# A change to a kernel

A Trainium2 kernel in Tile for eight cores. Each change is traced through the code before it is run; then its result is given, and at the end why.

## The inputs

From the reference program:

~~~python
kernel_name = 'mk_vit_tower_d1_tok_img768_r4_1944f4'
~~~

The reference program's inputs, by name, type and shape, before any split over the cores:

~~~text
x: bfloat16 [32, 3, 96, 96]
L0_tok_ln1_g: bfloat16 [768]
L0_tok_ln1_b: bfloat16 [768]
L0_tok_Wl: bfloat16 [768, 192]
L0_tok_bl: bfloat16 [192]
L0_tok_ln2_g: bfloat16 [192]
L0_tok_ln2_b: bfloat16 [192]
L0_attn_W_qkv: bfloat16 [192, 576]
L0_attn_b_qkv: bfloat16 [576]
L0_attn_W_out: bfloat16 [192, 192]
L0_attn_b_out: bfloat16 [192]
L0_ffn_w_router: bfloat16 [192, 8]
L0_ffn_wi: bfloat16 [8, 192, 768]
L0_ffn_wo: bfloat16 [8, 768, 192]
~~~

## The kernel

This version passes the check below.

~~~python
import ml_dtypes
import numpy as np
from concourse import mybir
from concourse.libnrt import PhysicalAddress, get_dma_mask_from_physical, logical_to_physical_core_id
BF = mybir.dt.bfloat16
F32 = mybir.dt.float32
ACT = mybir.ActivationFunctionType
ALU = mybir.AluOpType
AX = mybir.AxisListType
EPS = 1e-5
NEG = -30000.0
def input_shard_spec():
    return {"x": (("core_a", "core_b", "hbm"), None, None, None)}
class Consts:
    def __init__(self):
        self.cols, self.at, self.n = [], {}, 0
    def add(self, name, a):
        full = np.zeros((128, a.shape[1]), np.float32)
        full[: a.shape[0]] = a
        self.at[name] = (self.n, a.shape[0], a.shape[1])
        self.n += a.shape[1]
        self.cols.append(full)
    def array(self):
        return np.concatenate(self.cols, axis=1)
def make_consts():
    c = Consts()
    c.add("ident", np.eye(128))
    a = np.zeros((100, 36))
    pos = np.zeros((100, 72))
    for i in range(2):
        for q in range(36):
            a[64 * i + q, q + 1 :] = NEG
            pos[64 * i + q, 36 * i + q] = 1
    c.add("aneg", a)
    c.add("aneg3", np.concatenate([np.tile(a, (1, 3)), np.zeros((100, 20))], axis=1))
    c.add("pos", pos)
    sel = np.zeros((24, 8, 128))
    for g in range(8):
        for j in range(3):
            sel[3 * g + j, g, 36 * j : 36 * j + 36] = -1
    c.add("sel", sel.reshape(24, 1024))
    o = np.zeros((108, 2, 128))
    for p in range(108):
        j = p // 36
        for par in range(2):
            o[p, par, 48 * par + 16 * j : 48 * par + 16 * j + 16] = 1
    c.add("oblk", o.reshape(108, 256))
    c.add("tri", np.triu(np.ones((72, 72))))
    c.add("trs", np.triu(np.ones((72, 72)), 1))
    c.add("ones", np.ones((128, 96)))
    c.add("iota", np.tile(np.repeat(np.arange(1, 46), 8), (72, 1)))
    return c
def kernel(tc, ins, outs):
    nc = tc.nc
    out = outs[0]
    C = make_consts()
    cdram = nc.inline_tensor(C.array().astype(ml_dtypes.bfloat16), "cbf")
    km = np.zeros((128, 3), np.float32)
    for p in range(112):
        if p % 64 < 48:
            km[p, (p % 64) // 16] = 1
    fdram = nc.inline_tensor(np.concatenate([np.eye(128, dtype=np.float32), km], axis=1), "cf32")
    V, A, G, T, SP = nc.vector, nc.scalar, nc.gpsimd, nc.tensor, nc.sync
    with (
        tc.sbuf_pool(name="w", bufs=1) as wp,
        tc.psum_pool(name="ps", bufs=1) as pp,
    ):
        nbank = [0]
        def bank(i, shape, dt=F32):
            nbank[0] += 1
            return pp.tile(shape, dt, tag=f"b{i}", name=f"ps{nbank[0]}")
        def sb(shape, dt, name):
            return wp.tile(shape, dt, name=name)
        E = mybir.EngineType
        region = tc.manual_schedule(engines={E.PE, E.Activation, E.DVE, E.Pool})
        region.__enter__()
        xt = sb([112, 24, 96], BF, "xt")
        wg = sb([112, 8, 194], BF, "wg")
        fil = sb([128, 512], BF, "fil")
        selt = sb([16, 80], BF, "selt")
        V.memset(selt[:], 0.0)
        V.memset(fil[:].bitcast(F32), 0.0)
        V.memset(xt[32:64].bitcast(F32), 0.0)
        V.memset(wg[32:64].bitcast(F32), 0.0)
        def warm(b, n, cols=512):
            f = bank(b, [128, 512])
            for _ in range(n):
                T.matmul(f[:, 0:cols], fil[:, 0:128], fil[:, 0:cols], start=True, stop=True)
        x = ins["x"]
        Wl = ins["L0_tok_Wl"]
        wl = sb([48, 16, 192], BF, "wl")
        gb = sb([16, 2, 48], BF, "gb")
        wl_src = Wl[:, :].rearrange("(p k c) e -> c p k e", c=3, k=16)
        xv = x[:, :, :, :].rearrange("b c (hp p1) w -> c p1 b hp w", p1=16)
        def ldx(eng, c, b):
            eng.dma_start(out=xt[16 * c : 16 * c + 16, 6 * b : 6 * b + 6, :], in_=xv[c, :, b])
        def ldw(eng, c):
            eng.dma_start(out=wl[16 * c : 16 * c + 16], in_=wl_src[c])
        A.preload_act_table_set("natural_log_exp_and_others")
        G.dma_start(out=gb[:, 0], in_=ins["L0_tok_ln1_g"][:].rearrange("(p k) -> p k", p=16))
        G.affine_select(
            out=selt[:],
            in_=selt[:],
            compare_op=ALU.not_equal,
            fill=1.0,
            base=32,
            pattern=[[-1, 80]],
            channel_multiplier=1,
        )
        for c in range(3):
            ldw(SP, c)
        ldx(G, 0, 0)
        ldx(G, 1, 0)
        G.dma_start(out=gb[:, 1], in_=ins["L0_tok_ln1_b"][:].rearrange("(p k) -> p k", p=16))
        for c, b in ((2, 0), (2, 1), (0, 1), (2, 2), (0, 2), (0, 3), (2, 3)):
            ldx(SP, c, b)
        for c, b in ((1, 1), (1, 2), (1, 3)):
            ldx(G, c, b)
        bl = sb([1, 192], BF, "bl")
        g2 = sb([72, 192], BF, "g2")
        b2 = sb([72, 192], BF, "b2")
        G.dma_start(out=bl[:], in_=ins["L0_tok_bl"][:].rearrange("(o d) -> o d", o=1))
        cb = sb([128, C.n], BF, "cb")
        wr = sb([96, 2, 8], BF, "wr")
        cf = sb([128, 131], F32, "cf")
        wq = sb([97, 2, 576], BF, "wq")
        wo_ = sb([97, 2, 192], BF, "wout")
        SP.dma_start(out=wr[:], in_=ins["L0_ffn_w_router"][:, :].rearrange("(k p) c -> p k c", k=2))
        SP.dma_start(out=wo_[0:96], in_=ins["L0_attn_W_out"][:, :].rearrange("(k p) c -> p k c", k=2))
        SP.dma_start(out=cb[:], in_=cdram[:, :])
        SP.dma_start(out=wq[0:96], in_=ins["L0_attn_W_qkv"][:, :].rearrange("(k p) c -> p k c", k=2))
        SP.dma_start(out=cf[:], in_=fdram[:, :])
        G.dma_start(out=wo_[96:97, 1, :], in_=ins["L0_attn_b_out"][:].rearrange("(o d) -> o d", o=1))
        G.dma_start(out=g2[:], in_=ins["L0_tok_ln2_g"][:].partition_broadcast(72))
        G.dma_start(out=b2[:], in_=ins["L0_tok_ln2_b"][:].partition_broadcast(72))
        G.dma_start(out=wq[96:97, 1, :], in_=ins["L0_attn_b_qkv"][:].rearrange("(o d) -> o d", o=1))
        wi = sb([96, 8, 2, 768], BF, "wi")
        wo = sb([128, 8, 3, 2, 192], BF, "wo")
        for e in range(0, 8, 2):
            SP.dma_start(
                out=wi[:, e : e + 2].rearrange("p e k f -> p (e k) f"),
                in_=ins["L0_ffn_wi"][e : e + 2, :, :].rearrange("e (k p) f -> p (e k) f", k=2),
            )
        for e in range(0, 8, 2):
            SP.dma_start(
                out=wo[:, e : e + 2].rearrange("p e k s d -> p (e k) (s d)"),
                in_=ins["L0_ffn_wo"][e : e + 2, :, :].rearrange("e (k p s) d -> p (e k) (s d)", k=3, s=2),
            )
        def K(name):
            o, r, n = C.at[name]
            return cb[0:r, o : o + n]
        ident = K("ident")
        aneg, aneg3, pos = K("aneg"), K("aneg3"), K("pos")
        sel = K("sel").rearrange("p (g m) -> p g m", g=8)
        oblk = K("oblk").rearrange("p (a b) -> p a b", a=2)
        tri, trs = K("tri"), K("trs")
        o72 = K("ones")[0:72, 0:72]
        iota = K("iota").rearrange("p (c e) -> p c e", e=8)
        identf = cf[:, 0:128]
        kmask = cf[0:128, 128:131]
        eps = sb([128, 1], F32, "eps")
        V.memset(eps[:], EPS)
        on = sb([112, 96], BF, "on")
        V.memset(on[:], 1.0)
        V.memset(wg[0:48, :, 192:193], 1.0)
        V.memset(wg[64:112, :, 192:193], 1.0)
        xnT = sb([97, 2, 144], BF, "xnT")
        aT = sb([97, 2, 144], BF, "aT")
        xz = sb([97, 2, 3, 4, 128], BF, "xz")
        vblk = [sb([108, 2, 2, 2, 128], BF, f"vblk{pr}") for pr in range(2)]
        kb = [sb([128, 4, 128], BF, f"kb{hh}") for hh in range(2)]
        wqk = sb([97, 2, 2, 2, 128], BF, "wqk")
        wkm = sb([97, 2, 512], BF, "wkm")
        Gt = sb([72, 2, 8, 64], BF, "Gt")
        eo = sb([128, 4, 192], BF, "eo")
        ht = sb([128, 8, 6, 64], BF, "ht")
        every = sb([72, 7, 2, 192], BF, "every")
        def sm(name, shape, dt=F32):
            return wp.tile(shape, dt, name=name)
        def rstd_of(name, var_ap, shape):
            ln, r = sm(name + "l", shape), sm(name + "r", shape)
            A.activation(ln[:], var_ap, ACT.Ln, bias=eps[0:72])
            A.activation(r[:], ln[:], ACT.Exp, scale=-0.5)
            return r
        warm(7, 5)
        gp = bank(0, [48, 16])
        gq = bank(4, [48, 16])
        gbk = gb[:].rearrange("p g (k c) -> p g k c", c=3)
        def spread(dst, which):
            for c in range(3):
                T.matmul(dst[:], selt[:, 32 - 16 * c : 80 - 16 * c], gbk[:, which, :, c], start=(c == 0), stop=(c == 2))
        gs = sb([48, 16], F32, "gs")
        b1s = sb([48, 16], BF, "b1s")
        spread(gp, 0)
        V.tensor_copy(gs[:], gp[:])
        warm(7, 3)
        spread(gq, 1)
        for k in range(8):
            if k == 4:
                V.tensor_copy(b1s[:], gq[:])
            for s in range(2):
                o = wg[64 * s : 64 * s + 48, k, 0:192]
                i, g = wl[:, 8 * s + k], gs[:, 8 * s + k : 8 * s + k + 1]
                who = "VAVVAVVVAVVAVVAV"[2 * k + s]
                if who == "V":
                    V.tensor_scalar(o, i, g, None, ALU.mult)
                else:
                    A.activation(o, i, ACT.Copy, scale=g)
        Bp, cp_ = bank(1, [72, 192]), bank(3, [72, 192])
        for k in range(16):
            T.matmul(Bp[:], b1s[:, k : k + 1].to_broadcast([48, 72]), wl[:, k], start=(k == 0), stop=False)
        T.matmul(Bp[:], on[0:1, 0:72], bl[:], start=False, stop=True)
        for k in range(8):
            T.matmul(cp_[:], on[:, 0:72], wg[:, k, 0:192], start=(k == 0), stop=(k == 7))
        for hf in range(2):
            V.tensor_copy(xt[64:112, 12 * hf : 12 * hf + 12, 0:88], xt[0:48, 12 * hf : 12 * hf + 12, 8:96])
        xw = xt[:].rearrange("p r (w k) -> p (r w) k", k=16)
        y = [bank(i, [72, 193]) for i in (2, 6)]
        e2 = bank(0, [72, 2])
        Br, cs = sb([72, 192], F32, "Br"), sb([72, 192], F32, "cs")
        xsq, xs2 = [], []
        for t in range(2):
            xsq.append(sb([112, 72, 8], F32, f"xsq{t}"))
            xs2.append(sb([112, 72], BF, f"xs2{t}"))
            A.activation(xsq[t][:], xw[:, t::2, 0:8], ACT.Square)
        A.copy(cs[:], cp_[:])
        A.copy(Br[:], Bp[:])
        def y_of(t, ks):
            for k in ks:
                T.matmul(y[t][:], xw[:, t::2, k], wg[:, k, 0:193], start=(k == 0), stop=(k == 7))
        def e2_of(t):
            T.matmul(e2[:, t : t + 1], xs2[t][:], on[:, 0:1], start=True, stop=True)
        def red(t):
            with nc.allow_low_precision("partial sums of squares feed a bf16 matmul"):
                V.tensor_reduce(xs2[t][:], xsq[t][:], AX.X, ALU.add)
        def per_t(name, shape, dt=F32):
            return [sb(shape, dt, f"{name}{t}") for t in range(2)]
        nmu, msq, var = per_t("nmu", [72, 1]), per_t("msq", [72, 1]), per_t("var", [72, 1])
        z, yy, u, h, hc = (per_t(n, [72, 192]) for n in ("z", "yy", "u", "h", "hc"))
        lnt, r1, r2, r3w = per_t("lnt", [72, 3]), per_t("r1", [72, 1]), per_t("r2", [72, 1]), per_t("r3w", [72, 96])
        st2, st3 = per_t("st2", [72, 6]), per_t("st3", [72, 6])
        mv2, mv3 = per_t("mv2", [72, 2]), per_t("mv3", [72, 2])
        def nmu_of(t):
            V.tensor_scalar(nmu[t][:], y[t][:, 192:193], -1.0 / 768, None, ALU.mult)
        def msq_of(t):
            V.scalar_tensor_tensor(msq[t][:], y[t][:, 192:193], -1.0 / 768, nmu[t][:], ALU.mult, ALU.mult)
        def mom(t):
            nmu_of(t)
            msq_of(t)
        def var_of(t):
            V.scalar_tensor_tensor(var[t][:], e2[:, t : t + 1], 1.0 / 768, msq[t][:], ALU.mult, ALU.subtract)
            A.activation(lnt[t][:, 0:1], var[t][:], ACT.Ln, bias=eps[0:72])
            A.activation(r1[t][:], lnt[t][:, 0:1], ACT.Exp, scale=-0.5)
        def z_of(t):
            V.scalar_tensor_tensor(z[t][:], cs[:], nmu[t][:], y[t][:, 0:192], ALU.mult, ALU.add)
        def yy_of(t):
            V.scalar_tensor_tensor(yy[t][:], z[t][:], r1[t][:], Br[:], ALU.mult, ALU.add)
        def ln2(t):
            V.bn_stats(st2[t][:], yy[t][:])
        def ln2b(t):
            V.bn_aggr(mv2[t][:], st2[t][:])
            A.activation(lnt[t][:, 1:2], mv2[t][:, 1:2], ACT.Ln, bias=eps[0:72])
            A.activation(r2[t][:], lnt[t][:, 1:2], ACT.Exp, scale=-0.5)
        def u_of(t):
            V.scalar_tensor_tensor(u[t][:], yy[t][:], mv2[t][:, 0:1], g2[:], ALU.subtract, ALU.mult)
        def h_of(t):
            V.scalar_tensor_tensor(h[t][:], u[t][:], r2[t][:], b2[:], ALU.mult, ALU.add)
        def ln3(t):
            V.bn_stats(st3[t][:], h[t][:])
        def ln3b(t):
            V.bn_aggr(mv3[t][:], st3[t][:])
            A.activation(lnt[t][:, 2:3], mv3[t][:, 1:2], ACT.Ln, bias=eps[0:72])
            A.activation(r3w[t][:], lnt[t][:, 2:3].to_broadcast([72, 96]), ACT.Exp, scale=-0.5)
        def hc_of(t):
            V.tensor_scalar(hc[t][:], h[t][:], mv3[t][:, 0:1], None, ALU.subtract)
        wrs = bank(5, [96, 8])
        woT = bank(4, [96, 2, 2, 98], BF)
        wrc = sb([96, 2, 8], F32, "wrc")
        wrp = sb([96, 2, 2, 8], BF, "wrp")
        woTs = sb([96, 2, 2, 98], BF, "woTs")
        wrss = sb([96, 8], F32, "wrss")
        y_of(0, range(8))
        red(0)
        mom(0)
        z_of(0)
        y_of(1, range(4))
        e2_of(0)
        var_of(0)
        y_of(1, range(4, 8))
        red(1)
        for kc in range(2):
            T.matmul(wrs[:], on[0:96, :], wr[:, kc], start=(kc == 0), stop=(kc == 1))
        for dh in range(2):
            for kc in range(2):
                r = 96 + kc
                T.transpose(woT[:, dh, kc, 0:r], wo_[0:r, kc, 96 * dh : 96 * dh + 96], ident[0:r, 0:r])
        A.copy(wrss[:], wrs[:])
        e2_of(1)
        nmu_of(1)
        yy_of(0)
        msq_of(1)
        z_of(1)
        var_of(1)
        A.copy(woTs[:, :, 0, 0:96], woT[:, :, 0, 0:96])
        A.copy(woTs[:, :, 1, 0:97], woT[:, :, 1, 0:97])
        warm(7, 13)
        G.memset(xnT[96:97, 1, :], 1.0)
        G.memset(aT[96:97, 1, :], 1.0)
        for hh in range(2):
            G.memset(kb[hh][:].bitcast(F32), 0.0)
        G.tensor_scalar(wrss[:], wrss[:], 1.0 / 192, None, ALU.mult)
        G.tensor_tensor(
            out=wrc[:], in0=wr[:], in1=wrss[:].unsqueeze(1).to_broadcast([96, 2, 8]), op=ALU.subtract
        )
        G.tensor_copy(wrp[:, :, 0], wrc[:])
        G.tensor_tensor(out=wrp[:, :, 1], in0=wrc[:], in1=wrp[:, :, 0], op=ALU.subtract)
        for pr in range(2):
            G.memset(vblk[pr][:].bitcast(F32), 0.0)
        G.memset(xz[:].bitcast(F32), 0.0)
        for j in range(3):
            G.memset(xz[96:97, 1, j, :, 36 * j : 36 * j + 36], 1.0)
        G.memset(wqk[:].bitcast(F32), 0.0)
        G.memset(wkm[:].bitcast(F32), 0.0)
        for kc in range(2):
            r = 96 + kc
            src = wq[0:r, kc, 288:384].rearrange("p (a j c) -> p a j c", a=2, j=3)
            for a in range(2):
                dst = wkm[0:r, kc, 64 * a : 64 * a + 432].rearrange("p (j x) -> p j x", x=144)[:, :, 0:16]
                G.tensor_copy(dst, src[:, a])
            for qk in range(2):
                src = wq[0:r, kc, 192 * qk : 192 * qk + 192].rearrange("p (h a c) -> p h a c", h=2, a=2)
                dst = wqk[0:r, kc, qk].rearrange("p h (a c) -> p h a c", a=2)[:, :, :, 0:48]
                if qk == 0:
                    G.tensor_scalar(dst, src, 0.25, None, ALU.mult)
                else:
                    G.tensor_copy(dst, src)
        ln2(0)
        ln2b(0)
        u_of(0)
        yy_of(1)
        ln2(1)
        h_of(0)
        ln2b(1)
        ln3(0)
        u_of(1)
        ln3b(0)
        h_of(1)
        hc_of(0)
        ln3(1)
        wrf = sb([97, 2, 2, 8], F32, "wrf")
        wor = sb([97, 2, 2, 8], BF, "wor")
        S = [bank(1 + par, [100, 2, 2, 3, 36]) for par in range(2)]
        for par in range(2):
            T.matmul(
                S[par][:].rearrange("p h t j k -> p (h t j) k"),
                ident[0:100, 0:100],
                aneg.unsqueeze(1).to_broadcast([100, 12, 36]),
                start=True,
                stop=True,
            )
        warm(7, 2)
        htp = [bank((0, 4)[t], [96, 3, 72]) for t in range(2)]
        hT = per_t("hT", [96, 2, 72])
        def to_T(t):
            for kc in range(2):
                T.transpose(htp[t][:, kc], hc[t][:, 96 * kc : 96 * kc + 96], identf[0:72, 0:72])
        def to_xnT(t):
            T.matmul(htp[t][:, 2], r3w[t][:], identf[0:72, 0:72], start=True, stop=True)
            V.tensor_tensor(
                out=xnT[0:96, :, t::2],
                in0=hT[t][:],
                in1=htp[t][:, 2].unsqueeze(1).to_broadcast([96, 2, 72]),
                op=ALU.mult,
            )
        to_T(0)
        A.copy(hT[0][:], htp[0][:, 0:2])
        ln3b(1)
        hc_of(1)
        to_xnT(0)
        to_T(1)
        A.copy(hT[1][:], htp[1][:, 0:2])
        warm(7, 1)
        to_xnT(1)
        for j in range(3):
            G.tensor_copy(
                xz[0:96, :, j, :, 36 * j : 36 * j + 36],
                xnT[0:96].rearrange("p c (i q) -> p c i q", i=4),
            )
        qs = [sb([128, 144], BF, f"qs{hh}") for hh in range(2)]
        kp, kq = bank(7, [128, 144]), bank(6, [128, 3, 144])
        qp = [bank((3, 0)[hh], [128, 144]) for hh in range(2)]
        xnr = [xnT[0 : 96 + kc, kc] for kc in range(2)]
        def proj(dst, w):
            for kc in range(2):
                T.matmul(dst, w(kc, 96 + kc), xnr[kc], start=(kc == 0), stop=(kc == 1))
        proj(kp[:], lambda kc, r: wqk[0:r, kc, 1, 0])
        V.tensor_tensor(
            out=kb[0][:, :, 0:108].rearrange("p i (j k) -> p i j k", j=3),
            in0=kp[:].rearrange("p (i k) -> p i k", i=4).unsqueeze(2).to_broadcast([128, 4, 3, 36]),
            in1=kmask.unsqueeze(1).unsqueeze(3).to_broadcast([128, 4, 3, 36]),
            op=ALU.mult,
        )
        proj(qp[0][:], lambda kc, r: wqk[0:r, kc, 0, 0])
        A.copy(qs[0][:], qp[0][:])
        for j in range(3):
            proj(kq[:, j], lambda kc, r: wkm[0:r, kc, 128 * j : 128 * j + 128])
        A.copy(
            kb[1][:, :, 0:108].rearrange("p i (j k) -> p i j k", j=3),
            kq[:].rearrange("p j (i k) -> p i j k", i=4),
        )
        proj(qp[1][:], lambda kc, r: wqk[0:r, kc, 0, 1])
        V.tensor_copy(qs[1][:], qp[1][:])
        op = [bank((5, 4)[t], [72, 192]) for t in range(2)]
        for t in range(2):
            T.matmul(op[t][:], identf[0:72, 0:72], h[t][:], start=True, stop=True)
        mx = sb([100, 2, 2, 2, 3], BF, "mx")
        def s_of(hh):
            for im in range(4):
                for par in range(2):
                    t, i, b = im // 2, im % 2, 64 * par
                    T.matmul(
                        S[par][64 * i : 64 * i + 36, hh, t],
                        qs[hh][b : b + 48, 36 * im : 36 * im + 36],
                        kb[hh][b : b + 48, im, 0:108],
                        start=False,
                        stop=True,
                        skip_group_check=True,
                    )
            for par in range(2):
                V.tensor_reduce(mx[:, par, :, hh], S[par][:, hh], AX.X, ALU.max)
        s_of(0)
        s_of(1)
        wrr = bank(7, [97, 2, 2, 8])
        for kc in range(2):
            r = 96 + kc
            for dh in range(2):
                T.matmul(
                    wrr[0:r, kc], woTs[:, dh, kc, 0:r], wrp[:, dh], start=(dh == 0), stop=(dh == 1)
                )
        A.copy(wrf[0:96, 0], wrr[0:96, 0])
        A.copy(wrf[0:97, 1], wrr[0:97, 1])
        for kc in range(2):
            r = 96 + kc
            G.tensor_tensor(out=wrf[0:r, kc, 0], in0=wrf[0:r, kc, 0], in1=wrf[0:r, kc, 1], op=ALU.add)
            G.tensor_copy(wor[0:r, kc, 0], wrf[0:r, kc, 0])
            G.tensor_tensor(out=wor[0:r, kc, 1], in0=wrf[0:r, kc, 0], in1=wor[0:r, kc, 0], op=ALU.subtract)
        st_ = [bank((3, 6)[par], [128, 2, 4, 36]) for par in range(2)]
        for par in range(2):
            T.matmul(
                st_[par][:].rearrange("p h (t i) q -> p (h t) (i q)", t=2),
                aneg3,
                pos.unsqueeze(1).to_broadcast([100, 4, 72]),
                start=True,
                stop=True,
            )
        for hh in range(2):
            for im in range(4):
                for par in range(2):
                    b = 64 * par
                    T.matmul(
                        st_[par][:, hh, im],
                        kb[hh][b : b + 48, im],
                        qs[hh][b : b + 48, 36 * im : 36 * im + 36],
                        start=False,
                        stop=True,
                        skip_group_check=True,
                    )
        vps = [bank((7, 0)[pr], [128, 2, 4, 3, 16]) for pr in range(2)]
        def v_of(im):
            for j in range(3):
                for kc in range(2):
                    r = 96 + kc
                    T.matmul(
                        vps[im // 2][:, im % 2, :, j],
                        xz[0:r, kc, j, im],
                        wq[0:r, kc, 384:576].rearrange("p (g j d) -> p g j d", g=4, j=3)[:, :, j],
                        start=(kc == 0),
                        stop=(kc == 1),
                    )
        def v_out(pr, eng):
            for par in range(2):
                base = vblk[pr][:].rearrange("p i h a c -> p (i h) (a c)")
                eng(
                    base[:, :, 176 * par : 176 * par + 48],
                    vps[pr][0:108].rearrange("p i (h a) j d -> p (i h) a (j d)", h=2)[:, :, par],
                )
        v_of(0)
        v_of(1)
        v_out(0, A.copy)
        mxT = sb([24, 100], BF, "mxT")
        tp = bank(1, [24, 100], BF)
        T.transpose(tp[:], mx[:].rearrange("p a t h j -> p (a t h j)"), ident[0:100, 0:100])
        V.tensor_copy(mxT[:], tp[:])
        v_of(2)
        v_of(3)
        v_out(1, V.tensor_copy)
        pT = [sb([128, 2, 4, 36], BF, f"pT{par}") for par in range(2)]
        for hh in range(2):
            for par in range(2):
                for t in range(2):
                    for i in range(2):
                        T.matmul(
                            st_[par][:, hh, 2 * t + i],
                            sel[:, 4 * par + 2 * t + hh],
                            mxT[:, 64 * i : 64 * i + 36],
                            start=False,
                            stop=True,
                            skip_group_check=True,
                        )
                A.activation(pT[par][:, hh], st_[par][:, hh], ACT.Exp)
        dn, av = bank(2, [128, 2, 144]), bank(1, [128, 2, 144])
        ld, rd = per_t("ld", [96, 144]), per_t("rd", [96, 144])
        for hh in range(2):
            for par in range(2):
                T.matmul(
                    dn[:, hh],
                    oblk[:, par],
                    pT[par][0:108, hh].rearrange("p i q -> p (i q)"),
                    start=(par == 0),
                    stop=(par == 1),
                )
            A.activation(ld[hh][:], dn[0:96, hh], ACT.Ln)
        for hh in range(2):
            A.activation(rd[hh][:], ld[hh][:], ACT.Exp, scale=-1.0)
        for hh in range(2):
            for im in range(4):
                for par in range(2):
                    T.matmul(
                        av[:, hh, 36 * im : 36 * im + 36],
                        vblk[im // 2][:, im % 2, hh, par],
                        pT[par][0:108, hh, im],
                        start=(par == 0),
                        stop=(par == 1),
                    )
            V.tensor_tensor(out=aT[0:96, hh], in0=av[0:96, hh], in1=rd[hh][:], op=ALU.mult)
        raw = bank(3, [72, 2, 8])
        T.matmul(raw[:], fil[0:72, 0:72], fil[0:72, 0:16], start=True, stop=True)
        for t in range(2):
            for kc in range(2):
                T.matmul(
                    raw[:, t], hT[t][:, kc], wrc[:, kc], start=False, stop=True, skip_group_check=True
                )
        warm(7, 3)
        def logit(hh):
            r = 96 + hh
            for t in range(2):
                for pt in range(2):
                    T.matmul(
                        raw[:, t],
                        aT[0:r, hh, t::2],
                        wor[0:r, hh, pt],
                        start=False,
                        stop=True,
                        skip_group_check=True,
                    )
        def oproj(hh):
            r = 96 + hh
            for t in range(2):
                T.matmul(
                    op[t][:], aT[0:r, hh, t::2], wo_[0:r, hh], start=False, stop=True, skip_group_check=True
                )
        logit(0)
        oproj(0)
        logit(1)
        oproj(1)
        warm(7, 1)
        xn2 = per_t("xn2", [72, 192], BF)
        top = sb([72, 2, 8], F32, "top")
        M = sb([72, 2, 2, 8], BF, "M")
        st4, mv4 = sm("st4", [72, 2, 6]), sm("mv4", [72, 2, 2])
        for t in range(2):
            V.max(top[:, t], raw[:, t])
        V.tensor_tensor(
            out=M[:],
            in0=raw[:].unsqueeze(2).to_broadcast([72, 2, 2, 8]),
            in1=top[:, :, 0:2].unsqueeze(3).to_broadcast([72, 2, 2, 8]),
            op=ALU.is_equal,
        )
        for t in range(2):
            V.bn_stats(st4[:, t], op[t][:])
        for t in range(2):
            V.bn_aggr(mv4[:, t], st4[:, t])
        r4 = rstd_of("r4", mv4[:, :, 1], [72, 2])
        pb = bank(6, [72, 2, 2, 8])
        T.matmul(
            pb[:].rearrange("p t k e -> p t (k e)"),
            tri,
            M[:, 0].rearrange("p k e -> p (k e)").unsqueeze(1).to_broadcast([72, 2, 16]),
            start=True,
            stop=True,
        )
        T.matmul(pb[:, 0], trs, M[:, 1], start=False, stop=True, skip_group_check=True)
        T.matmul(pb[:, 1], tri, M[:, 1], start=False, stop=True, skip_group_check=True)
        for t in range(2):
            T.matmul(
                pb[:, :, 1],
                o72,
                M[:, t, 0].unsqueeze(1).to_broadcast([72, 2, 8]),
                start=False,
                stop=True,
                skip_group_check=True,
            )
        warm(7, 5)
        D = per_t("D", [72, 45, 8], BF)
        G.memset(Gt[:].bitcast(F32), 0.0)
        G.memset(ht[:].bitcast(F32), 0.0)
        G.memset(every[:].bitcast(F32), 0.0)
        pm = sb([72, 2, 2, 8], F32, "pm")
        pf = sb([72, 2, 8], BF, "pf")
        V.tensor_tensor(out=pm[:], in0=pb[:], in1=M[:], op=ALU.mult)
        V.tensor_tensor(out=pf[:], in0=pm[:, :, 0], in1=pm[:, :, 1], op=ALU.add)
        nb, nm = sm("nb", [72, 2]), sm("nm", [72, 2])
        for t in range(2):
            V.tensor_tensor(
                out=D[t][:],
                in0=iota,
                in1=pf[:, t].unsqueeze(1).to_broadcast([72, 45, 8]),
                op=ALU.is_equal,
            )
        V.scalar_tensor_tensor(nb[:], mv4[:, :, 0], -1.0, r4[:], ALU.mult, ALU.mult)
        A.activation(xn2[1][:], op[1][:], ACT.Identity, bias=nb[:, 1:2], scale=r4[:, 1:2])
        V.tensor_scalar(xn2[0][:], op[0][:], mv4[:, 0, 0:1], r4[:, 0:1], ALU.subtract, ALU.mult)
        V.scalar_tensor_tensor(nm[:], top[:, :, 0], -1.0, r4[:], ALU.mult, ALU.mult)
        ein = sb([96, 2, 8, 45], BF, "ein")
        eps_ = [bank((0, 6)[kc], [96, 45, 8]) for kc in range(2)]
        for t in range(2):
            for kc in range(2):
                T.matmul(
                    eps_[kc][:], xn2[t][:, 96 * kc : 96 * kc + 96], D[t][:], start=(t == 0), stop=(t == 1)
                )
        warm(7, 1)
        ex, den = sb([72, 2, 8], F32, "ex"), sm("den", [72, 2])
        for t in range(2):
            A.activation(
                ex[:, t],
                raw[:, t],
                ACT.Exp,
                bias=nm[:, t : t + 1],
                scale=r4[:, t : t + 1],
                accum_out=den[:, t : t + 1],
            )
        for eh in range(2):
            for kc in range(2):
                (V.tensor_copy if kc else A.copy)(
                    ein[:, kc, 4 * eh : 4 * eh + 4],
                    eps_[kc][:].rearrange("p c e -> p e c")[:, 4 * eh : 4 * eh + 4],
                )
        rden = sm("rden", [72, 2])
        V.reciprocal(rden[:], den[:])
        gate = sb([72, 2, 8], BF, "gate")
        V.tensor_tensor(out=gate[:], in0=ex[:], in1=rden[:].unsqueeze(2).to_broadcast([72, 2, 8]), op=ALU.mult)
        for t in range(2):
            G.tensor_tensor(
                out=Gt[:, t, :, 0:45],
                in0=D[t][:].rearrange("p c e -> p e c"),
                in1=gate[:, t].unsqueeze(2).to_broadcast([72, 8, 45]),
                op=ALU.mult,
            )
        cT = sb([128, 4, 2, 72], BF, "cT")
        for e in range(8):
            hp = bank((1, 2, 3, 7)[e % 4], [128, 6, 45])
            for f in range(6):
                kk, s = f // 2, f % 2
                for kc in range(2):
                    T.matmul(
                        hp[:, f],
                        wi[:, e, kc, 256 * kk + s : 256 * kk + 256 : 2],
                        ein[:, kc, e],
                        start=(kc == 0),
                        stop=(kc == 1),
                    )
            if e % 2:
                V.tensor_scalar(ht[:, e, :, 0:45], hp[:], 0.0, None, ALU.max)
            else:
                A.activation(ht[:, e, :, 0:45], hp[:], ACT.Relu)
        cp = bank(0, [128, 4, 2, 72], BF)
        for pr in range(4):
            for t in range(2):
                T.transpose(
                    cp[:, pr, t], Gt[:, t, 2 * pr : 2 * pr + 2].rearrange("p e s -> p (e s)"), ident[0:72, 0:72]
                )
        A.copy(cT[:], cp[:])
        zps = [bank((6, 1, 2, 3)[pr], [128, 192]) for pr in range(4)]
        for pr in range(4):
            for f in range(6):
                kk, s = f // 2, f % 2
                for j in range(2):
                    T.matmul(
                        zps[pr][64 * j : 64 * j + 64],
                        ht[:, 2 * pr + j, f],
                        wo[:, 2 * pr + j, kk, s],
                        start=(f == 0),
                        stop=(f == 5),
                        skip_group_check=True,
                    )
            (A.copy if pr % 2 else V.tensor_copy)(eo[:, pr], zps[pr][:])
        res = sb([72, 2, 192], BF, "res")
        for pr in range(4):
            for t in range(2):
                T.matmul(op[t][:], cT[:, pr, t], eo[:, pr], start=False, stop=True, skip_group_check=True)
        V.tensor_copy(res[:, 0], op[0][:])
        A.copy(res[:, 1], op[1][:])
        region.__exit__(None, None, None)
        with tc.collective(replica_groups=[list(range(8))], shared_outs=[every[:]], sems=1) as cc:
            for arm in tc.SwitchCoreId([mybir.EngineType.Pool], n=128):
                rank = arm.logical % 8
                total = 0
                if rank == 0:
                    cc.wait_entry_barrier(synchronizes=[every[:]])
                    for r in range(1, 8):
                        src = logical_to_physical_core_id(arm.logical - rank + r)
                        total += bin(get_dma_mask_from_physical(src, arm.pa.phys)).count("1")
                    cc.wait_inc(cc.sems[0], total, acquire=[every[:]])
                else:
                    dst = PhysicalAddress.from_phys(logical_to_physical_core_id(arm.logical - rank))
                    cc.remote_dma(
                        every[:, rank - 1],
                        res[:],
                        remote_sem=cc.sems[0],
                        pid=dst.pnc,
                        routing_id=dst.rid,
                        dma_engine_mask=get_dma_mask_from_physical(arm.pa.phys, dst.phys),
                    )
        ov = out[:, :, :].rearrange("(r i) n d -> r (i n d)", r=8).rearrange("r (p f) -> p r f", p=72)
        SP.dma_start(out=ov[:, 0], in_=res[:].rearrange("p t d -> p (t d)"))
        SP.dma_start(out=ov[:, 1:8], in_=every[:].rearrange("p r t d -> p r (t d)"))
~~~

## The check

Each version is built for the chip and then run in the instruction-level simulator with its race detector on. The run must end, and the outputs must be finite and agree with the reference within bounds. A version can fail by a data race, a semaphore race, a deadlock, NaN or inf, wrong values, a read of memory that it has not written, or a refusal by the build. The simulator fills memory that was never written with NaN and refuses most reads of bytes that still belong to an earlier tile. Tile gives a tile its slot at its first write; tiles of one tag take their slots in the order in which the code first writes them, while other ready work may be reordered; a deadlock over slots is found when the kernel is built.

## Change 1, to the kernel above

~~~diff
--- before.py
+++ after.py
@@ -58,7 +58,7 @@
     km = np.zeros((128, 3), np.float32)
     for p in range(112):
         if p % 64 < 48:
-            km[p, (p % 64) // 16] = 1
+            km[p, (p % 64) // 16] = 0.25
     fdram = nc.inline_tensor(np.concatenate([np.eye(128, dtype=np.float32), km], axis=1), "cf32")
     V, A, G, T, SP = nc.vector, nc.scalar, nc.gpsimd, nc.tensor, nc.sync
     with (
@@ -182,6 +182,12 @@
             A.activation(ln[:], var_ap, ACT.Ln, bias=eps[0:72])
             A.activation(r[:], ln[:], ACT.Exp, scale=-0.5)
             return r
+        A.copy(
+            xz[:].rearrange("p c j i m -> p (c j i m)").bitcast(F32).rearrange("p (a b) -> p a b", b=256),
+            fil[0:97].bitcast(F32).unsqueeze(1).to_broadcast([97, 6, 256]),
+        )
+        V.memset(wqk[:].bitcast(F32), 0.0)
+        V.memset(wkm[:].bitcast(F32), 0.0)
         warm(7, 5)
         gp = bank(0, [48, 16])
         gq = bank(4, [48, 16])
@@ -303,7 +309,15 @@
         var_of(1)
         A.copy(woTs[:, :, 0, 0:96], woT[:, :, 0, 0:96])
         A.copy(woTs[:, :, 1, 0:97], woT[:, :, 1, 0:97])
-        warm(7, 13)
+        warm(7, 8)
+        wrr = bank(3, [97, 2, 2, 8])
+        for kc in range(2):
+            r = 96 + kc
+            for dh in range(2):
+                T.matmul(
+                    wrr[0:r, kc], woTs[:, dh, kc, 0:r], wrp[:, dh], start=(dh == 0), stop=(dh == 1)
+                )
+        warm(7, 5)
         G.memset(xnT[96:97, 1, :], 1.0)
         G.memset(aT[96:97, 1, :], 1.0)
         for hh in range(2):
@@ -316,11 +330,8 @@
         G.tensor_tensor(out=wrp[:, :, 1], in0=wrc[:], in1=wrp[:, :, 0], op=ALU.subtract)
         for pr in range(2):
             G.memset(vblk[pr][:].bitcast(F32), 0.0)
-        G.memset(xz[:].bitcast(F32), 0.0)
         for j in range(3):
             G.memset(xz[96:97, 1, j, :, 36 * j : 36 * j + 36], 1.0)
-        G.memset(wqk[:].bitcast(F32), 0.0)
-        G.memset(wkm[:].bitcast(F32), 0.0)
         for kc in range(2):
             r = 96 + kc
             src = wq[0:r, kc, 288:384].rearrange("p (a j c) -> p a j c", a=2, j=3)
@@ -330,12 +341,18 @@
             for qk in range(2):
                 src = wq[0:r, kc, 192 * qk : 192 * qk + 192].rearrange("p (h a c) -> p h a c", h=2, a=2)
                 dst = wqk[0:r, kc, qk].rearrange("p h (a c) -> p h a c", a=2)[:, :, :, 0:48]
-                if qk == 0:
-                    G.tensor_scalar(dst, src, 0.25, None, ALU.mult)
-                else:
-                    G.tensor_copy(dst, src)
+                G.tensor_copy(dst, src)
         ln2(0)
         ln2b(0)
+        wrf = sb([97, 2, 2, 8], F32, "wrf")
+        wor = sb([97, 2, 2, 8], BF, "wor")
+        A.copy(wrf[0:96, 0], wrr[0:96, 0])
+        A.copy(wrf[0:97, 1], wrr[0:97, 1])
+        for kc in range(2):
+            r = 96 + kc
+            G.tensor_tensor(out=wrf[0:r, kc, 0], in0=wrf[0:r, kc, 0], in1=wrf[0:r, kc, 1], op=ALU.add)
+            G.tensor_copy(wor[0:r, kc, 0], wrf[0:r, kc, 0])
+            G.tensor_tensor(out=wor[0:r, kc, 1], in0=wrf[0:r, kc, 0], in1=wor[0:r, kc, 0], op=ALU.subtract)
         u_of(0)
         yy_of(1)
         ln2(1)
@@ -347,40 +364,45 @@
         h_of(1)
         hc_of(0)
         ln3(1)
-        wrf = sb([97, 2, 2, 8], F32, "wrf")
-        wor = sb([97, 2, 2, 8], BF, "wor")
-        S = [bank(1 + par, [100, 2, 2, 3, 36]) for par in range(2)]
-        for par in range(2):
-            T.matmul(
-                S[par][:].rearrange("p h t j k -> p (h t j) k"),
-                ident[0:100, 0:100],
-                aneg.unsqueeze(1).to_broadcast([100, 12, 36]),
-                start=True,
-                stop=True,
-            )
+        S = [[bank(((1, 2), (7, 3))[hh][par], [100, 2, 3, 36]) for par in range(2)] for hh in range(1)]
+        def s_mask(hh):
+            for par in range(2):
+                T.matmul(
+                    S[hh][par][:].rearrange("p t j k -> p (t j) k"),
+                    ident[0:100, 0:100],
+                    aneg.unsqueeze(1).to_broadcast([100, 6, 36]),
+                    start=True,
+                    stop=True,
+                )
+        s_mask(0)
         warm(7, 2)
-        htp = [bank((0, 4)[t], [96, 3, 72]) for t in range(2)]
+        htp = [bank((0, 6)[t], [96, 2, 72]) for t in range(2)]
+        r3p = bank(3, [96, 2, 72])
         hT = per_t("hT", [96, 2, 72])
+        op = [bank((5, 4)[t], [72, 192]) for t in range(2)]
+        def op_h(t):
+            T.matmul(op[t][:], identf[0:72, 0:72], h[t][:], start=True, stop=True)
         def to_T(t):
             for kc in range(2):
                 T.transpose(htp[t][:, kc], hc[t][:, 96 * kc : 96 * kc + 96], identf[0:72, 0:72])
         def to_xnT(t):
-            T.matmul(htp[t][:, 2], r3w[t][:], identf[0:72, 0:72], start=True, stop=True)
+            T.matmul(r3p[:, t], r3w[t][:], identf[0:72, 0:72], start=True, stop=True)
             V.tensor_tensor(
                 out=xnT[0:96, :, t::2],
                 in0=hT[t][:],
-                in1=htp[t][:, 2].unsqueeze(1).to_broadcast([96, 2, 72]),
+                in1=r3p[:, t].unsqueeze(1).to_broadcast([96, 2, 72]),
                 op=ALU.mult,
             )
         to_T(0)
-        A.copy(hT[0][:], htp[0][:, 0:2])
+        A.copy(hT[0][:], htp[0][:])
         ln3b(1)
         hc_of(1)
         to_xnT(0)
         to_T(1)
-        A.copy(hT[1][:], htp[1][:, 0:2])
-        warm(7, 1)
+        A.copy(hT[1][:], htp[1][:])
+        op_h(0)
         to_xnT(1)
+        op_h(1)
         for j in range(3):
             G.tensor_copy(
                 xz[0:96, :, j, :, 36 * j : 36 * j + 36],
@@ -404,22 +426,23 @@
         A.copy(qs[0][:], qp[0][:])
         for j in range(3):
             proj(kq[:, j], lambda kc, r: wkm[0:r, kc, 128 * j : 128 * j + 128])
-        A.copy(
+        A.activation(
             kb[1][:, :, 0:108].rearrange("p i (j k) -> p i j k", j=3),
             kq[:].rearrange("p j (i k) -> p i j k", i=4),
+            ACT.Copy,
+            scale=0.25,
         )
         proj(qp[1][:], lambda kc, r: wqk[0:r, kc, 0, 1])
         V.tensor_copy(qs[1][:], qp[1][:])
-        op = [bank((5, 4)[t], [72, 192]) for t in range(2)]
-        for t in range(2):
-            T.matmul(op[t][:], identf[0:72, 0:72], h[t][:], start=True, stop=True)
+        S.append([bank((7, 3)[par], [100, 2, 3, 36]) for par in range(2)])
+        s_mask(1)
         mx = sb([100, 2, 2, 2, 3], BF, "mx")
         def s_of(hh):
             for im in range(4):
                 for par in range(2):
                     t, i, b = im // 2, im % 2, 64 * par
                     T.matmul(
-                        S[par][64 * i : 64 * i + 36, hh, t],
+                        S[hh][par][64 * i : 64 * i + 36, t],
                         qs[hh][b : b + 48, 36 * im : 36 * im + 36],
                         kb[hh][b : b + 48, im, 0:108],
                         start=False,
@@ -427,24 +450,10 @@
                         skip_group_check=True,
                     )
             for par in range(2):
-                V.tensor_reduce(mx[:, par, :, hh], S[par][:, hh], AX.X, ALU.max)
+                V.tensor_reduce(mx[:, par, :, hh], S[hh][par][:], AX.X, ALU.max)
         s_of(0)
         s_of(1)
-        wrr = bank(7, [97, 2, 2, 8])
-        for kc in range(2):
-            r = 96 + kc
-            for dh in range(2):
-                T.matmul(
-                    wrr[0:r, kc], woTs[:, dh, kc, 0:r], wrp[:, dh], start=(dh == 0), stop=(dh == 1)
-                )
-        A.copy(wrf[0:96, 0], wrr[0:96, 0])
-        A.copy(wrf[0:97, 1], wrr[0:97, 1])
-        for kc in range(2):
-            r = 96 + kc
-            G.tensor_tensor(out=wrf[0:r, kc, 0], in0=wrf[0:r, kc, 0], in1=wrf[0:r, kc, 1], op=ALU.add)
-            G.tensor_copy(wor[0:r, kc, 0], wrf[0:r, kc, 0])
-            G.tensor_tensor(out=wor[0:r, kc, 1], in0=wrf[0:r, kc, 0], in1=wor[0:r, kc, 0], op=ALU.subtract)
-        st_ = [bank((3, 6)[par], [128, 2, 4, 36]) for par in range(2)]
+        st_ = [bank((0, 6)[par], [128, 2, 4, 36]) for par in range(2)]
         for par in range(2):
             T.matmul(
                 st_[par][:].rearrange("p h (t i) q -> p (h t) (i q)", t=2),
@@ -465,7 +474,7 @@
                         stop=True,
                         skip_group_check=True,
                     )
-        vps = [bank((7, 0)[pr], [128, 2, 4, 3, 16]) for pr in range(2)]
+        vps = [bank((1, 2)[pr], [128, 2, 4, 3, 16]) for pr in range(2)]
         def v_of(im):
             for j in range(3):
                 for kc in range(2):
@@ -487,60 +496,63 @@
         v_of(0)
         v_of(1)
         v_out(0, A.copy)
-        mxT = sb([24, 100], BF, "mxT")
-        tp = bank(1, [24, 100], BF)
+        mxT = sb([24, 128], BF, "mxT")
+        tp = bank(7, [24, 100], BF)
         T.transpose(tp[:], mx[:].rearrange("p a t h j -> p (a t h j)"), ident[0:100, 0:100])
-        V.tensor_copy(mxT[:], tp[:])
+        V.tensor_copy(mxT[:, 0:100], tp[:])
         v_of(2)
         v_of(3)
         v_out(1, V.tensor_copy)
         pT = [sb([128, 2, 4, 36], BF, f"pT{par}") for par in range(2)]
+        mxi = mxT[:].rearrange("p (i q) -> p i q", i=2)[:, :, 0:36]
+        for par in range(2):
+            for hh in range(2):
+                for t in range(2):
+                    T.matmul(
+                        st_[par][:, hh, 2 * t : 2 * t + 2],
+                        sel[:, 4 * par + 2 * t + hh],
+                        mxi,
+                        start=False,
+                        stop=True,
+                        skip_group_check=True,
+                    )
         for hh in range(2):
             for par in range(2):
-                for t in range(2):
-                    for i in range(2):
-                        T.matmul(
-                            st_[par][:, hh, 2 * t + i],
-                            sel[:, 4 * par + 2 * t + hh],
-                            mxT[:, 64 * i : 64 * i + 36],
-                            start=False,
-                            stop=True,
-                            skip_group_check=True,
-                        )
                 A.activation(pT[par][:, hh], st_[par][:, hh], ACT.Exp)
-        dn, av = bank(2, [128, 2, 144]), bank(1, [128, 2, 144])
+        dn = [bank((3, 7)[hh], [128, 144]) for hh in range(2)]
+        av = [bank((1, 2)[hh], [128, 144]) for hh in range(2)]
         ld, rd = per_t("ld", [96, 144]), per_t("rd", [96, 144])
         for hh in range(2):
             for par in range(2):
                 T.matmul(
-                    dn[:, hh],
+                    dn[hh][:],
                     oblk[:, par],
                     pT[par][0:108, hh].rearrange("p i q -> p (i q)"),
                     start=(par == 0),
                     stop=(par == 1),
                 )
-            A.activation(ld[hh][:], dn[0:96, hh], ACT.Ln)
+            A.activation(ld[hh][:], dn[hh][0:96], ACT.Ln)
         for hh in range(2):
             A.activation(rd[hh][:], ld[hh][:], ACT.Exp, scale=-1.0)
         for hh in range(2):
             for im in range(4):
                 for par in range(2):
                     T.matmul(
-                        av[:, hh, 36 * im : 36 * im + 36],
+                        av[hh][:, 36 * im : 36 * im + 36],
                         vblk[im // 2][:, im % 2, hh, par],
                         pT[par][0:108, hh, im],
                         start=(par == 0),
                         stop=(par == 1),
                     )
-            V.tensor_tensor(out=aT[0:96, hh], in0=av[0:96, hh], in1=rd[hh][:], op=ALU.mult)
-        raw = bank(3, [72, 2, 8])
+            V.tensor_tensor(out=aT[0:96, hh], in0=av[hh][0:96], in1=rd[hh][:], op=ALU.mult)
+        raw = bank(0, [72, 2, 8])
         T.matmul(raw[:], fil[0:72, 0:72], fil[0:72, 0:16], start=True, stop=True)
         for t in range(2):
             for kc in range(2):
                 T.matmul(
                     raw[:, t], hT[t][:, kc], wrc[:, kc], start=False, stop=True, skip_group_check=True
                 )
-        warm(7, 3)
+        warm(6, 1)
         def logit(hh):
             r = 96 + hh
             for t in range(2):
@@ -581,7 +593,7 @@
         for t in range(2):
             V.bn_aggr(mv4[:, t], st4[:, t])
         r4 = rstd_of("r4", mv4[:, :, 1], [72, 2])
-        pb = bank(6, [72, 2, 2, 8])
+        pb = bank(3, [72, 2, 2, 8])
         T.matmul(
             pb[:].rearrange("p t k e -> p t (k e)"),
             tri,
@@ -622,7 +634,7 @@
         V.tensor_scalar(xn2[0][:], op[0][:], mv4[:, 0, 0:1], r4[:, 0:1], ALU.subtract, ALU.mult)
         V.scalar_tensor_tensor(nm[:], top[:, :, 0], -1.0, r4[:], ALU.mult, ALU.mult)
         ein = sb([96, 2, 8, 45], BF, "ein")
-        eps_ = [bank((0, 6)[kc], [96, 45, 8]) for kc in range(2)]
+        eps_ = [bank((2, 6)[kc], [96, 45, 8]) for kc in range(2)]
         for t in range(2):
             for kc in range(2):
                 T.matmul(
@@ -658,7 +670,7 @@
             )
         cT = sb([128, 4, 2, 72], BF, "cT")
         for e in range(8):
-            hp = bank((1, 2, 3, 7)[e % 4], [128, 6, 45])
+            hp = bank((1, 3, 7, 2)[e % 4], [128, 6, 45])
             for f in range(6):
                 kk, s = f // 2, f % 2
                 for kc in range(2):
@@ -680,7 +692,7 @@
                     cp[:, pr, t], Gt[:, t, 2 * pr : 2 * pr + 2].rearrange("p e s -> p (e s)"), ident[0:72, 0:72]
                 )
         A.copy(cT[:], cp[:])
-        zps = [bank((6, 1, 2, 3)[pr], [128, 192]) for pr in range(4)]
+        zps = [bank((6, 1, 3, 7)[pr], [128, 192]) for pr in range(4)]
         for pr in range(4):
             for f in range(6):
                 kk, s = f // 2, f % 2
~~~

### Trace

1. The diff in order:
   - `km` entries become 0.25 (fp32 constant behind `kmask`).
   - New early fills: an `A.copy` into `xz` from `fil`, and V memsets of `wqk` and `wkm`.
   - `warm(7, 13)` splits into 8 and 5, with the `wrr` product (bank 3, reading `woTs` and `wrp`) between them.
   - The G memsets of `xz`, `wqk`, `wkm` are removed; the q scaling is removed.
   - `wrf`/`wor` move up behind `ln2b(0)`.
   - `S` becomes four tiles (banks 1, 2, then 7, 3). `htp` uses banks 0, 6, `r3p` bank 3, and `op` is created earlier.
   - `kb[1]` is copied with scale 0.25; `st_` uses banks 0, 6 and `vps` banks 1, 2.
   - `mxT` widens to 128 columns, and the max subtraction uses one matmul per (par, hh, t).
   - `dn` and `av` are split into tiles, and `raw`, `pb`, `eps_`, `hp`, `zps` change banks.

2. Fill of `xz`. Is the operand shape legal? `xz` is [97, 2, 3, 4, 128] in bf16, so 3072 elements, or 1536 fp32 words, which is 6 x 256. `fil[0:97].bitcast(F32)` gives [97, 256], broadcast to [97, 6, 256]. Source and destination agree, and `fil` was zeroed by `V.memset(fil[:].bitcast(F32), 0.0)`. The later ones-row, `G.memset(xz[96:97, 1, j, ...], 1.0)`, still follows in code. Shapes and order hold.

3. `wqk` and `wkm`. The V memsets stand before the G copies into `wqk` and `wkm`, and both tiles are created above them. For `wkm`, [97, 2, 512] halves to 256 words per row. Nothing reads them before the zeros land, since the tracked order covers it.

4. The scale of 1/4. Previously q was multiplied by 0.25 inside `wqk`. Now `kb[0]` takes `kp` times `kmask` (0.25 on its own group, 0 elsewhere), and `kb[1]` takes `kq` with `scale=0.25`. Both `hh` values therefore receive exactly one factor of 0.25, bias row included. `kmask` has no other reader. The values stay equivalent.

5. The `wrr` block. Its matmul is
   `T.matmul(wrr[0:r, kc], woTs[:, dh, kc, 0:r], wrp[:, dh], ...)`.
   Who has written each operand by this line?
   - `woTs`: the two `A.copy(woTs[...])` lines stand directly above, covering `0:96` of kc 0 and `0:97` of kc 1, for both `dh`. These are the ranges read with r = 96 and r = 97.
   - `wrp`: created as `sb([96, 2, 2, 8], BF, "wrp")`. Its writers are `G.tensor_copy(wrp[:, :, 0], wrc[:])` and `G.tensor_tensor(out=wrp[:, :, 1], in0=wrc[:], in1=wrp[:, :, 0], op=ALU.subtract)`.

6. Where do those writers stand? The hunk puts the `wrr` loop after `warm(7, 8)`, followed by `warm(7, 5)` and `G.memset(xnT[96:97, 1, :], 1.0)`. Then come the `kb` memsets, the `wrss` scaling, the `wrc` subtraction, and only then the two `wrp` writes. The next hunk shows the second `wrp` write as an unchanged context line, below the new block. So both writes come later in code than the read. In the passing code the `wrr` block stood after `s_of(1)`, well below them.

7. Can the tracker still order the read behind the writes? Dependencies come from access history in trace order. At the first trip (kc 0, dh 0) `wrp` has no earlier writer, so no read-after-write edge exists. The later G writes instead become write-after-read against this matmul. No `memset` of `wrp` appears anywhere, and its tag is its own name with `bufs=1`, so no other code line fills it. All four trips, through kc 1, dh 1, read `wrp[:, dh]` unwritten.

8. What follows from that read? The bytes hold the simulator's NaN fill. `wrr` would be NaN, then `wrf`, `wor`, `raw` and routing. The read itself is met first. The tile also has no first write when it is read, so an address problem at the build is conceivable; the Trainium skill does not say how that case ends, and no printed line settles it.

9. Could a wait cycle form? G's `wrp` write waits on the matmul, and the matmul waits on `woTs` and on bank 3's earlier reader. That reader is `A.copy(cs[:], cp_[:])`, which precedes it. Nothing in that chain returns to `wrp`, so these printed dependencies form no cycle.

10. Banks before the scores. Bank 3 runs `cp_`, `wrr`, `r3p`, `qp[0]`, `S[1][1]`, `dn[0]`, `pb`, then `hp`. `wrr` is drained by the moved `A.copy(wrf...)` lines before `r3p`, `qp[0]` by `A.copy(qs[0])` before `s_mask(1)`, and `S[1][1]` by the `mx` reduction before `dn`. Bank 7: `kp` is read by the `kb[0]` multiply before `S[1][0]`, then `tp` and `dn[1]` follow. Each predecessor's reader precedes the successor.

11. Later banks. Bank 0 passes `htp[0]`, `qp[1]`, `st_[0]`, `raw`, `cp`; `raw` is last read by `ex` before `cp`. Bank 6 passes `htp[1]`, `kq`, `st_[1]`, a warm tile, `eps_[1]`, `zps[0]`. Banks 4 and 5: `woT` and `wrs` are copied out before `op_h`. No slot is re-used ahead of its reader.

12. Accumulation in the split `S`. `s_mask` starts with `start=True` over [100, 6, 36], 216 columns, and `s_of` adds with `start=False` into rows 0–35 and 64–99, inside those columns. The Trainium skill's PSUM page says a first matmul clears the bank's written-bits; here every tile has a bank alone, so no other open group loses them.

13. `mxT`. Columns 100 to 127 are never written. Does `mxi` read them? It takes q 0–35 of each 64-wide half: columns 0–35 and 64–99. The unwritten tail stays unread. The output `st_[par][:, hh, 2t:2t+2]` is [128, 2, 36], matching.

14. Weighing: one fault remains, certain on every schedule, namely the four `wrr` matmuls reading `wrp` before either G instruction that fills it. NaN downstream would be its consequence, and a refusal by the build is the less likely form. The forecast is a failure on a read of memory never written.

Verdict before the run: it reads memory that it has not written, or goes out of bounds (chance of passing: 3 in 100).

### Result

The version read memory that it had not written, or went out of bounds.

~~~text
concourse.bass_interp.WorkerFailure: Worker process crashed during simulation: 1 (exit code 1), 2 (exit code 1), 3 (exit code 1), 4 (exit code 1), 5 (exit code 1), 6 (exit code 1), 7 (exit code 1), 8 (exit code 1)
Worker 1 raised RuntimeError: Attempt to read data for sbuf tensor wrp_298 (id: 78) accessed memory that's uninitialized
(The other workers' errors are in this exception's `raised`, and on stderr.)
~~~

## Trying a fix

Step 7 of the trace already found this fault: the refused tensor `wrp_298` is the tile `wrp` that the moved `wrr` matmuls read. A repair must put both Pool writes of `wrp`, with the `wrss` and `wrc` instructions that feed them, ahead of that early product.

~~~diff
--- before.py
+++ after.py
@@ -310,4 +310,10 @@
         A.copy(woTs[:, :, 0, 0:96], woT[:, :, 0, 0:96])
         A.copy(woTs[:, :, 1, 0:97], woT[:, :, 1, 0:97])
+        G.tensor_scalar(wrss[:], wrss[:], 1.0 / 192, None, ALU.mult)
+        G.tensor_tensor(
+            out=wrc[:], in0=wr[:], in1=wrss[:].unsqueeze(1).to_broadcast([96, 2, 8]), op=ALU.subtract
+        )
+        G.tensor_copy(wrp[:, :, 0], wrc[:])
+        G.tensor_tensor(out=wrp[:, :, 1], in0=wrc[:], in1=wrp[:, :, 0], op=ALU.subtract)
         warm(7, 8)
         wrr = bank(3, [97, 2, 2, 8])
@@ -323,10 +329,4 @@
         for hh in range(2):
             G.memset(kb[hh][:].bitcast(F32), 0.0)
-        G.tensor_scalar(wrss[:], wrss[:], 1.0 / 192, None, ALU.mult)
-        G.tensor_tensor(
-            out=wrc[:], in0=wr[:], in1=wrss[:].unsqueeze(1).to_broadcast([96, 2, 8]), op=ALU.subtract
-        )
-        G.tensor_copy(wrp[:, :, 0], wrc[:])
-        G.tensor_tensor(out=wrp[:, :, 1], in0=wrc[:], in1=wrp[:, :, 0], op=ALU.subtract)
         for pr in range(2):
             G.memset(vblk[pr][:].bitcast(F32), 0.0)
~~~

Both halves of `wrp` are now written before the four `wrr` matmuls in code, so those reads gain an edge to their writers. The new wait runs from TensorE to Pool to `A.copy(wrss[:], wrs[:])` to the earlier `wrs` matmuls, and closes no cycle. No tile or bank is added. The main remaining risk is a fault in the many changed banks or views that this read hid; a recount of their readers found none. Chance of passing: 90 in 100.

The patched version passed the check.

The run confirms that both `wrp` writes now precede the `wrr` matmuls and that no further fault stopped this version in the simulator; it was not run on a chip. The patch cures the fault and keeps the early product. It changes one order besides: Pool's `xnT`, `aT` and `kb` memsets, which need nothing from `wrss`, now stand behind its scaling. Placing them above the moved lines would also serve.

## Why change 1 failed

The deciding rule is that of dependency tracking: dependencies follow the order of the traced lines. A read placed before every write has no producer to wait for, and the later writes must wait for the read. In the kernel before the change, the `wrr` loop stood after `s_of(1)`, below both writes.

On a chip (not run) the matmul would multiply `woTs` by whatever bytes SBUF held there. `wrf`, `wor` and the routing logits in `raw` would be wrong, with nothing to report it. That is harm.

The trace in hindsight. The forecast before the first run was right, by the real cause. Steps 6 and 7 decided it.

Step 10 is false where it says "Bank 3 runs `cp_`, `wrr`, `r3p`, `qp[0]`, `S[1][1]`, `dn[0]`, `pb`, then `hp`": `zps[2]` follows, since `(6, 1, 3, 7)[2]` is 3. `hp` is drained by the `ht` writes first, so the conclusion of that step stands.

The result settles step 8's doubt: the build accepted the kernel, and the simulator stopped at the read. The patched version keeps the bank layout of steps 10 to 13, and it passed.

To carry over. When a matmul block is moved earlier, find, for each operand, every writer whose values the block needs and confirm that it stands above the new position; here the `woTs` copies stand above it, while the Pool lines filling `wrp` were left below.
